# A change to a kernel

A Trainium2 kernel in raw Bass. Each change is traced through the code before it is run; then its result is given, and at the end why.

## The inputs

The reference program's inputs, by name, type and shape:

~~~text
x: float32 [32, 64, 128]
ctx_1024: float32 [32, 64, 128]
fside_BxSx3_0: float32 [32, 64, 3]
L0_attn_gain: float32 []
L0_attn_w_q: float32 [128, 128]
L0_attn_w_k: float32 [128, 128]
L0_attn_w_v: float32 [128, 128]
L0_attn_w_o: float32 [128, 128]
L0_xattn_Wq: float32 [128, 128]
L0_xattn_bq: float32 [128]
L0_xattn_Wk: float32 [128, 128]
L0_xattn_bk: float32 [128]
L0_xattn_Wv: float32 [128, 128]
L0_xattn_bv: float32 [128]
L0_xattn_Wo: float32 [128, 128]
L0_xattn_bo: float32 [128]
L0_ffn_w_gate: int32 [384, 128]
L0_ffn_w_up: int32 [384, 128]
L0_ffn_w_down: int32 [128, 384]
L1_attn_w_q: float32 [128, 128]
L1_attn_s_q: float32 []
L1_attn_b_q: float32 [128]
L1_attn_w_k: float32 [128, 128]
L1_attn_s_k: float32 []
L1_attn_b_k: float32 [128]
L1_attn_w_v: float32 [128, 128]
L1_attn_s_v: float32 []
L1_attn_b_v: float32 [128]
L1_attn_w_o: float32 [128, 128]
L1_attn_s_o: float32 []
L1_attn_b_o: float32 [128]
L1_xattn_Wq: float32 [128, 128]
L1_xattn_bq: float32 [128]
L1_xattn_Wk: float32 [128, 128]
L1_xattn_bk: float32 [128]
L1_xattn_Wv: float32 [128, 128]
L1_xattn_bv: float32 [128]
L1_xattn_Wo: float32 [128, 128]
L1_xattn_bo: float32 [128]
L1_xattn_P: float32 [16, 16]
L1_ffn_w_gate: float32 [384, 128]
L1_ffn_w_up: float32 [384, 128]
L1_ffn_w_down: float32 [128, 384]
L2_attn_w_attn: float32 [128, 384]
L2_attn_w_proj: float32 [128, 128]
L2_xattn_ln_m_g: float32 [128]
L2_xattn_ln_m_b: float32 [128]
L2_xattn_ln_l_g: float32 [128]
L2_xattn_ln_l_b: float32 [128]
L2_xattn_Wq: float32 [128, 1024]
L2_xattn_Wkv: float32 [128, 2048]
L2_xattn_Wout: float32 [1024, 128]
L2_ffn_base_w: float32 [128, 128]
L2_ffn_base_b: float32 [128]
L2_ffn_lora_A: float32 [8, 128, 16]
L2_ffn_lora_B: float32 [8, 16, 128]
L2_ffn_router_w: float32 [8, 128]
L2_ffn_router_b: float32 [8]
L3_attn_Wq: float32 [128, 128]
L3_attn_Wk: float32 [128, 128]
L3_attn_Wv: float32 [128, 128]
L3_attn_conv_q: float32 [128, 4]
L3_attn_conv_k: float32 [128, 4]
L3_attn_conv_v: float32 [128, 4]
L3_attn_Wb: float32 [128, 4]
L3_attn_fir_s: float32 [128, 3]
L3_attn_fir_m: float32 [128, 15]
L3_attn_fir_l: float32 [128, 64]
L3_attn_gW1: float32 [2688, 256]
L3_attn_gb1: float32 [256]
L3_attn_gW2: float32 [256, 20]
L3_attn_gb2: float32 [20]
L3_attn_log_tau: float32 [4]
L3_attn_eps_logit: float32 [4, 5]
L3_attn_norm_w: float32 [32]
L3_attn_Wo: float32 [128, 128]
L3_xattn_Wq: float32 [128, 128]
L3_xattn_bq: float32 [128]
L3_xattn_Wk: float32 [128, 128]
L3_xattn_bk: float32 [128]
L3_xattn_Wv: float32 [128, 128]
L3_xattn_bv: float32 [128]
L3_xattn_Wo: float32 [128, 128]
L3_xattn_bo: float32 [128]
L3_ffn_router_w: float32 [128, 8]
L3_ffn_w1: float32 [8, 128, 128]
L3_ffn_w2: float32 [8, 128, 128]
L3_ffn_shared_gate_up: float32 [128, 256]
L3_ffn_shared_down: float32 [128, 128]
L3_ffn_shared_gate_w: float32 [128, 1]
~~~

## The kernel

This version passes the check below. Parts that the changes do not touch are left out, as marked.

~~~python
from contextlib import ExitStack
import numpy as np
import concourse.bass as bass
from concourse import mybir
ALU = mybir.AluOpType
ACT = mybir.ActivationFunctionType
AX = mybir.AxisListType.X
F32 = mybir.dt.float32
I32 = mybir.dt.int32
P = 128
SEQ = 64
B = 32
# ... lines 13 to 15 left out
TS = 2
ST = TS * P
# ... lines 18 to 31 left out
def constants():
# ... lines 33 to 35 left out
    c["ident"] = (i == j)
# ... lines 37 to 67 left out
    at, n = {}, 0
    for name, w in widths:
        at[name] = (n, w)
# ... lines 71 to 98 left out
    def up(self, name=None):
        self.n += 1
        if name:
            self.also(name)
        return self.sem, 1
# ... lines 104 to 106 left out
    def at(self, name, stream=None):
        return self.sem, self.known[(*self.label, (stream or self.stream).round, name)] if self.known else 1
# ... lines 109 to 131 left out
def decoder(nc, x, ctx_in, coords, const_d, aw_d, raw_d, intw_d, cw_d, stat_d, fd_d, out, known):
    es = ExitStack()
    with es:
# ... lines 135 to 138 left out
        X = sb("X", [P, NT, P])
# ... lines 140 to 156 left out
        T, A, V, G, S = nc.tensor, nc.scalar, nc.vector, nc.gpsimd, nc.sync
# ... lines 158 to 163 left out
        for s, st in enumerate(streams):
# ... lines 165 to 197 left out
        ident = cc("ident")
# ... lines 199 to 243 left out
        def vector_prologue():
# ... lines 245 to 253 left out
            V.tensor_reduce(s9[:, :], w9, AX, ALU.max, apply_absolute_value=True).then_inc(*v.up())
# ... lines 255 to 257 left out
            V.tensor_reduce(SM[:, 0:4], sq4, AX, ALU.add).then_inc(*v.up("l0a.sums"))
# ... lines 259 to 328 left out
        def tensor_prologue():
# ... lines 330 to 332 left out
            for k in range(4):
                if k >= 2:
                    T.wait_ge(*a.at(f"ctx.columns{k - 2}"))
                for j in range(4):
                    m = T.transpose(PS[k % 2][:, 0, j * P:(j + 1) * P], ctok[:, 4 * k + j, :], ident)
# ... lines 338 to 340 left out
            for w in range(9):
                m = T.transpose(PS[1][:, 1 + w // 4, (w % 4) * P:(w % 4 + 1) * P], q9t[:, w, :], ident)
            m.then_inc(*p.up("l1f.weights_t"))
            T.wait_ge(*v.at("l0a.weights"))
            for w in range(4):
                m = T.transpose(PS[0][:, 1, w * P:(w + 1) * P], sq4[:, w, :], ident)
            m.then_inc(*p.up("l0a.weights_t"))
            T.wait_ge(*a.at("ctx.normed"))
            for k in range(4, 8):
                T.wait_ge(*a.at(f"ctx.columns{k - 2}"))
                for j in range(4):
                    m = T.transpose(PS[k % 2][:, 0, j * P:(j + 1) * P], cnt[:, 4 * (k - 4) + j, :], ident)
                m.then_inc(*p.up(f"ctx.columns{k}"))
        def scalar_prologue():
# ... lines 355 to 357 left out
            for k in range(4):
                A.wait_ge(*p.at(f"ctx.columns{k}"))
                A.copy(CT[:, 4 * k * P:4 * (k + 1) * P], PS[k % 2][:, 0, :]).then_inc(*a.up(f"ctx.columns{k}"))
# ... lines 361 to 365 left out
            for k in range(3):
                n = min(4, 9 - 4 * k)
                A.copy(L1F[:, 4 * k:4 * k + n, :],
                       PS[1][:, 1 + k, 0:n * P].rearrange("p (w d) -> p w d", d=P)).then_inc(*a.up())
            A.wait_ge(*p.at("l0a.weights_t"))
            A.copy(L0A[:, :, :], PS[0][:, 1, :].rearrange("p (w d) -> p w d", d=P)).then_inc(*a.up())
            for k in range(4, 8):
                A.wait_ge(*p.at(f"ctx.columns{k}"))
                A.copy(CN[:, 4 * (k - 4) * P:4 * (k - 3) * P], PS[k % 2][:, 0, :]).then_inc(*a.up(f"ctx.columns{k}"))
# ... lines 375 to 401 left out
        def pool_norm(st, k, factor=1.0, eps=1e-5):
# ... lines 403 to 412 left out
        def keep_clock(st, bank, first, second):
            for _ in range(second if st.s else first):
                T.matmul(st.ps[:, bank, 0:ST], lhsT=ident, rhs=CC[:, 0:ST], start=True, stop=True)
        def tensor_norm(st, k, early=()):
# ... lines 417 to 424 left out
            for j in range(TS):
                m = T.transpose(st.ps[:, 0, j * P:(j + 1) * P], st.xn[:, j, :], ident)
            m.then_inc(*st.pe.up(f"{k}.xt"))
            yield
        def scalar_norm(st, k, early=()):
# ... lines 430 to 433 left out
            A.copy(st.xt[:, :], st.ps[:, 0, 0:ST]).then_inc(*st.act.up(f"{k}.xt"))
            yield
        def tensor_values(st, k, src, weight, bank):
# ... lines 437 to 441 left out
            m.then_inc(*st.pe.up(f"{k}.values"))
        def scalar_values(st, k, bank):
            A.wait_ge(*st.pe.at(f"{k}.values"))
            for g in range(2):
                rows = slice(64 * g, 64 * g + 64)
                A.copy(st.vo[rows, :, g, :, 0:HD],
                       st.ps[rows, bank, 0:SQ * SEQ].rearrange("p (n h d) -> p n h d", h=2, d=HD)).then_inc(
                    *st.act.up(f"{k}.values{g}"))
        def vector_softmax(st, k, width, E):
            v = st.dve
            for r in range(GR):
# ... lines 453 to 458 left out
                V.tensor_reduce(mx, sc3, AX, ALU.max).then_inc(*v.up())
# ... lines 460 to 464 left out
        def scalar_softmax(st, k, parts, scale):
            def kept(u, r):
                A.wait_ge(*u.pe.at(f"{k}.turned{r}"))
                A.copy(parts(u)[1][:, 512 * r:512 * r + 512], u.ps[:, r, :]).then_inc(*u.act.up(f"{k}.turned{r}"))
            E = parts(st)[0]
# ... lines 470 to 480 left out
        def tensor_softmax(st, k, parts, weigh, lag):
            E = parts(st)[0]
            for r in range(GR):
                yield
                T.wait_ge(*st.act.at(f"{k}.exps{r}"))
                for n in range(4):
                    m = T.transpose(st.ps[:, r, n * P:(n + 1) * P], E[:, (4 * r + n) * P:(4 * r + n + 1) * P], ident)
# ... lines 488 to 532 left out
        def tensor_features(st, k):
            yield
            T.wait_ge(*st.dve.at(f"{k}.weighed"))
            for j in range(TS):
                m = T.transpose(st.ps[:, 1, j * P:(j + 1) * P], st.on[:, j, :], ident)
# ... lines 538 to 551 left out
        def tensor_attention(st, k, w, src, mix=False, rope=False):
# ... lines 553 to 607 left out
        def scalar_attention(st, k, w, masks=None, mix=None, rope=False, scale_v=1.0, own=False):
# ... lines 609 to 650 left out
        def vector_attention(st, k, w, masks=None, mix=None, rope=None, scale_o=1.0):
# ... lines 652 to 677 left out
                    V.wait_ge(*v.now())
                    V.tensor_tensor(rq[:, 0, :, :], rq[:, 0, :, :], rq[:, 1, :, :], ALU.add).then_inc(
                        *v.up(f"{k}.rotated"))
                    yield
                    V.wait_ge(*v.now())
                    for n, (dst, mask) in enumerate(((qm, "parity"), (km, "pair"))):
                        V.tensor_scalar(dst[:, :, 0, :], rq[:, 0, n, :].rearrange("p (q t) -> p q t", q=SQ),
                                        cc(mask)[:, 0:1], None, ALU.mult).then_inc(*v.up(f"{k}.operands" if n else None))
                else:
                    for h in range(2):
                        o = masks + 2 * h
                        V.tensor_scalar(qm[:, :, h, :], ps[:, 0, 0:ST].rearrange("p (q t) -> p q t", q=SQ),
                                        MASKS[:, o:o + 1], MASKS[:, o + 1:o + 2], ALU.mult, ALU.add).then_inc(
                            *v.up(f"{k}.operands" if h else None))
            yield
            yield from vector_softmax(st, k, SEQ, E)
            yield from vector_weigh(st, k, None)
            yield
            yield
            V.wait_ge(*st.pool.at(f"{k}.xb"))
            yield from vector_project(st, k, scale_o, st.xb[:, :, :])
            yield
        def pool_attention(st, k, w):
            yield from pool_norm(st, k)
            G.wait_ge(*st.dve.at(f"{k}.xn1"))
            G.tensor_tensor(st.xb[:, :, :], st.x[:, :, :], bc(w(f"{k}_bo"), 1, TS), ALU.add).then_inc(
                *st.pool.up(f"{k}.xb"))
            for _ in range(5):
                yield
        def tensor_l0_attention(st):
            k, ps, ar = "L0a", st.ps, st.ar
            w = L0A[:, :, :].rearrange("p w d -> p (w d)")
            qf = ar[:, 0:512].rearrange("p (j n) -> p j n", j=TS)
            vt, mm = ar[:, 1024:1024 + ST], ar[:, 2048:2560]
            g4 = ar[:, 1536:2048].rearrange("p (a b n) -> p a b n", a=2, b=2)
            yield from tensor_norm(st, k)
            T.wait_ge(*st.act.at(f"{k}.xt"))
            for j in range(TS):
                T.matmul(ps[:, j, 0:2 * P], lhsT=st.xt[:, j * P:(j + 1) * P], rhs=w[:, 0:2 * P], start=True, stop=True)
            T.matmul(ps[:, 2, 0:ST], lhsT=w[:, 2 * P:3 * P], rhs=st.xt[:, :], start=True, stop=True).then_inc(
                *st.pe.up(f"{k}.qkv"))
            yield
            yield
            keep_clock(st, 3, 3, 3)
            yield
            T.wait_ge(*st.dve.at(f"{k}.qk"))
            for q in range(SQ):
                rows = slice(SEQ * (q % 2), SEQ * (q % 2) + SEQ)
                m = T.matmul(ps[:, q % 2, (q // 2) * P:(q // 2 + 1) * P], lhsT=qf[rows, q // 2, 0:P],
# ... lines 727 to 732 stand in the diff
            for q in range(SQ):
                m = T.matmul(ps[:, 3, q * P:(q + 1) * P], lhsT=g4[:, q % 2, q // 2, :], rhs=w[:, 3 * P:4 * P],
                             start=True, stop=True)
            m.then_inc(*st.pe.up(f"{k}.mixed"))
            yield
            T.wait_ge(*st.act.at(f"{k}.mixed"))
            for q in range(SQ):
                rows = slice(SEQ * (q % 2), SEQ * (q % 2) + SEQ)
                m = T.matmul(ps[rows, 3, (q // 2) * P:(q // 2 + 1) * P], lhsT=vt[:, q * SEQ:(q + 1) * SEQ],
                             rhs=mm[:, q * P:(q + 1) * P], start=True, stop=True)
            m.then_inc(*st.pe.up(f"{k}.out"))
            yield
        def scalar_l0_attention(st):
            k, ps, ar, a = "L0a", st.ps, st.ar, st.act
            sq = ar[:, 512:1024].rearrange("p (j n d) -> p j n d", j=TS, d=HD)
            pq = ps[:, 0:TS, 0:2 * P].rearrange("p j (n d) -> p j n d", d=HD)
            g4 = ar[:, 1536:2048].rearrange("p (a b n) -> p a b n", a=2, b=2)
# ... lines 750 to 756 stand in the diff
            A.activation(g4, g4, ACT.Exp, scale=0.125).then_inc(*a.up(f"{k}.exps"))
            yield
            A.wait_ge(*st.pe.at(f"{k}.mixed"))
            A.copy(ar[:, 2048:2560], ps[:, 3, :]).then_inc(*a.up(f"{k}.mixed"))
            yield
            yield
        def vector_rsqrt(v, y, x_, tmp):
            yi, xi = y.bitcast(I32), x_.bitcast(I32)
            yield
            V.wait_ge(*v.now())
            V.tensor_scalar(yi, xi, 1, None, ALU.logical_shift_right).then_inc(*v.up())
            yield
            V.wait_ge(*v.now())
            V.tensor_scalar(yi, yi, -1, 0x5f3759df, ALU.mult, ALU.add).then_inc(*v.up())
            for _ in range(3):
                yield
                V.wait_ge(*v.now())
                V.tensor_tensor(tmp, y, x_, ALU.mult).then_inc(*v.up())
                yield
                V.wait_ge(*v.now())
                V.scalar_tensor_tensor(tmp, tmp, -0.5, y, ALU.mult, ALU.mult).then_inc(*v.up())
                yield
                V.wait_ge(*v.now())
                V.scalar_tensor_tensor(y, tmp, 1.5, y, ALU.add, ALU.mult).then_inc(*v.up())
            yield
        def vector_l0_attention(st):
            k, ps, ar, v = "L0a", st.ps, st.ar, st.dve
            qk = ar[:, 0:512].rearrange("p (j n d) -> p j n d", j=TS, d=HD)
            sq = ar[:, 512:1024].rearrange("p (j n d) -> p j n d", j=TS, d=HD)
            pq = ps[:, 0:TS, 0:2 * P].rearrange("p j (n d) -> p j n d", d=HD)
            ss = st.sc[:, 64:128].rearrange("p (j n) -> p j n", j=TS)
            g4 = ar[:, 1536:2048].rearrange("p (a b n) -> p a b n", a=2, b=2)
            mx = st.sc[:, 128:132].rearrange("p (a b) -> p a b", a=2)
            yield from vector_norm(st, k)
            yield
            V.wait_ge(*st.act.at(f"{k}.squares"))
            V.tensor_reduce(ss, sq, AX, ALU.add).then_inc(*v.up())
            yield
            yield from vector_rsqrt(v, st.sc[:, 256:320], st.sc[:, 64:128], st.sc[:, 320:384])
            V.wait_ge(*v.now())
            V.tensor_tensor(st.sc[:, 64:128], st.sc[:, 64:128], st.sc[:, 256:320], ALU.mult).then_inc(*v.up())
            yield
            V.wait_ge(*v.now())
            V.tensor_scalar(ss, ss, float(1 / np.sqrt(HD)), 1e-4, ALU.mult, ALU.add).then_inc(*v.up())
            yield
            V.wait_ge(*v.now())
            V.reciprocal(ss, ss).then_inc(*v.up())
            yield
            V.wait_ge(*v.now())
# ... lines 806 to 812 left out
            V.tensor_reduce(mx, g4, AX, ALU.max).then_inc(*v.up())
# ... lines 814 to 818 left out
            V.tensor_reduce(mx, g4, AX, ALU.add).then_inc(*v.up())
# ... lines 820 to 892 left out
        def scalar_part_a(st):
            for i in range(NITER):
# ... lines 895 to 902 left out
                A.copy(XT[:, st.cols], st.ps[:, 0, 0:ST]).then_inc(*st.act.up("L1f.xt"))
                yield
        def vector_part_a(st):
            v = st.dve
            for i in range(NITER):
# ... lines 908 to 915 left out
                V.tensor_reduce(st.sc[:, 4:5], XT[:, st.cols], AX, ALU.max, apply_absolute_value=True).then_inc(*v.up())
# ... lines 917 to 938 left out
        bank = [PS[n // 4][:, n % 4, :] for n in range(8)]
# ... lines 940 to 949 left out
        def scalar_cross_weights(name, first):
# ... lines 951 to 953 left out
            for b in range(2):
                for g in range(2):
                    A.copy(heads[:, b, g, :, :], bank[3 + 2 * g + b].rearrange("p (c d) -> p c d", d=P)).then_inc(
                        *main.act.up(f"{name}.kept" if b and g else None))
        def tensor_scales(name, most):
            p, v, n = main.pe, main.dve, most.shape[1]
            T.wait_ge(*v.at(f"{name}.most"))
            for j in range(n):
                m = T.transpose(bank[7][0:1, j * P:(j + 1) * P], most[:, j:j + 1], ident)
# ... lines 963 to 966 left out
        def vector_scales(name, n, dst, factor=None):
# ... lines 968 to 970 left out
            V.tensor_reduce(top[:, 0:n], bank[7][0:1, 0:n * P].rearrange("p (a b) -> p a b", a=n), AX,
# ... lines 972 to 983 left out
        def tensor_idle(b, n):
            for _ in range(n):
                T.matmul(bank[b], lhsT=ident, rhs=CC[:, 0:512], start=True, stop=True)
# ... lines 987 to 993 left out
        def tensor_angles(n):
            for j in range(4):
                m = T.transpose(bank[n % 2][0:8, j * P:(j + 1) * P], sc8[:, 4 * n + j, :], ident)
# ... lines 997 to 1017 left out
            tensor_scales("up", AM[:, 12:14])
# ... lines 1019 to 1052 left out
        def scalar_rotation(n):
            for c in range(2):
                A.wait_ge(*main.pe.at(f"rotation{n}{c}"))
                A.copy(ROT[:, c, 512 * n:512 * n + 512], bank[ROTATION[n][c]]).then_inc(*main.act.up(f"rotation{n}{c}"))
        def scalar_angles(n):
            A.wait_ge(*main.pe.at(f"angles{n}"))
            A.copy(XQ[n % 2][0:8, :], bank[n % 2][0:8, :]).then_inc(*main.act.up(f"angles{n}"))
        def scalar_l1_ffn():
# ... lines 1061 to 1076 left out
            for c in range(NC):
                for n in range(6):
                    e = 6 * c + n
                    A.wait_ge(*p.at(f"hidden{e}"))
                    A.copy((U if n < 3 else Gt)[:, n % 3, c * CH:(c + 1) * CH], bank[e % 8]).then_inc(*a.up(f"hidden{e}"))
# ... lines 1082 to 1095 left out
            A.copy(G1S[0:80, :], bank[2][0:80, 0:256]).then_inc(*a.up("gate.sums"))
# ... lines 1097 to 1120 left out
        def vector_l1_ffn():
# ... lines 1122 to 1144 left out
            V.tensor_reduce(AM[:, 12:14], AM[:, 1:11].rearrange("p (a b) -> p a b", a=2), AX, ALU.max).then_inc(
# ... lines 1146 to 1165 left out
            V.tensor_reduce(AM[:, 12:13], AM[:, 1:5], AX, ALU.max).then_inc(*v.up("gated.most"))
# ... lines 1167 to 1180 left out
            V.tensor_reduce(AM[:, 12:13], AM[:, 1:5], AX, ALU.max).then_inc(*v.up("product.most"))
# ... lines 1182 to 1207 left out
        def vector_prepare_c():
# ... lines 1209 to 1214 left out
            V.tensor_reduce(PR5[:, 28:32], PR5[:, 4:24].rearrange("p (h c) -> p h c", c=5), AX, ALU.add).then_inc(*v.up())
# ... lines 1216 to 1274 left out
        def scalar_l2_attention(st):
# ... lines 1276 to 1291 left out
            A.copy(st.ot[:, :], st.ps[:, 1, 0:ST]).then_inc(*a.up(f"{k}.features"))
# ... lines 1293 to 1345 left out
        def tensor_cross(st):
            G2, O2 = (cross_w[:, m:m + 2, :, :].rearrange("p m c d -> p (m c) d") for m in (0, 2))
            for n in range(len(JOBS) + LAG["out"]):
# ... lines 1349 to 1378 left out
                if n == 1:
                    for q in range(SQ):
                        m = T.transpose(st.ps[:, 3, q * P:(q + 1) * P], st.kvt[:, q, :], ident)
                    m.then_inc(*st.pe.up("L2x.tokens"))
                    yield
                for st, j in at_lag(st, n, LAG["turn"]):
                    d = Cross(st, j)
                    T.wait_ge(*st.dve.at(f"{d.name}.shares"))
                    for o in range(0, 4 * P, P):
                        m = T.transpose(d.bank[:, o:o + P], d.buf[:, o:o + P], ident)
# ... lines 1389 to 1401 left out
        def scalar_cross(st):
            for n in range(len(JOBS) + LAG["weigh"]):
                for st, j in at_lag(st, n, LAG["weigh"]):
# ... lines 1405 to 1407 left out
                    A.copy(d.weighed, d.sums.rearrange("p q g t -> p g q t")).then_inc(*st.act.up(f"{d.name}.weighed"))
                    yield
                for st, j in at_lag(st, n, 0):
                    d = Cross(st, j)
                    A.wait_ge(*st.pe.at(f"{d.name}.queries"))
                    A.copy(d.buf.rearrange("p (q g t) -> p q g t", q=2, g=4),
                           d.bank.rearrange("p (g q t) -> p q g t", g=4, q=2)).then_inc(*st.act.up(f"{d.name}.queries"))
                    yield
                for st, j in at_lag(st, n, LAG["turn"]):
                    d = Cross(st, j)
                    A.wait_ge(*st.pe.at(f"{d.name}.turned"))
                    A.copy(d.buf, d.bank).then_inc(*st.act.up(f"{d.name}.turned"))
# ... lines 1420 to 1425 left out
        def vector_cross(st):
            for n in range(len(JOBS) + LAG["out"]):
                for st, j in at_lag(st, n, LAG["turn"]):
# ... lines 1429 to 1431 left out
                    V.tensor_reduce(d.total, d.blocks, AX, ALU.add).then_inc(*v.up())
# ... lines 1433 to 1439 left out
                for st, j in at_lag(st, n, LAG["scores"]):
# ... lines 1441 to 1443 left out
                    V.tensor_reduce(d.most, scores, AX, ALU.max).then_inc(*v.up())
# ... lines 1445 to 1475 left out
        def vector_ranks(v, lg, gt, cnt, ties=None):
# ... lines 1477 to 1484 left out
                V.tensor_tensor(ties, ties, bc(cc("before").rearrange("p (e j) -> p e j", e=NE), 1, TS),
                                ALU.mult).then_inc(*v.up())
# ... lines 1487 to 1491 left out
            V.tensor_reduce(cnt, gt, AX, ALU.add).then_inc(*v.up())
            yield
        def tensor_l2_ffn(st):
# ... lines 1495 to 1507 left out
            for j in range(TS):
                m = T.transpose(ps[:, 0, j * P:(j + 1) * P], ws[:, j, :], ident)
# ... lines 1510 to 1519 left out
        def scalar_l2_ffn(st):
# ... lines 1521 to 1527 left out
            A.copy(st.ar[:, ST:2 * ST], st.ps[:, 0, 0:ST]).then_inc(*st.act.up(f"{k}.shares_t"))
            yield
            yield
        def vector_l2_ffn(st):
# ... lines 1532 to 1542 left out
            V.tensor_reduce(mx, lg, AX, ALU.max).then_inc(*v.up())
# ... lines 1544 to 1553 left out
            V.tensor_reduce(mx, lg, AX, ALU.add).then_inc(*v.up())
# ... lines 1555 to 1561 left out
            V.wait_ge(*v.now())
            V.tensor_tensor(lg, lg, bc(mx, 2, NE), ALU.mult).then_inc(*v.up())
            yield
            V.wait_ge(*v.now())
            for j in range(TS):
                V.tensor_tensor(ws[:, j, :].rearrange("p (e r) -> p e r", e=NE),
                                p3[:, j, 0:P].rearrange("p (e r) -> p e r", e=NE), bc(lg[:, j, :], 2, P // NE),
                                ALU.mult).then_inc(*v.up(f"{k}.shares" if j else None))
            yield
            V.wait_ge(*st.pool.at(f"{k}.xb"))
            V.wait_ge(*st.pe.at(f"{k}.out"))
            V.tensor_tensor(st.x[:, :, :], st.xb[:, :, :], ps[:, 2, 0:ST].rearrange("p (j d) -> p j d", d=P),
                            ALU.add).then_inc(*v.up(f"{k}.x"))
            yield
        def pool_l2_ffn(st):
            k = "L2f"
            yield from pool_norm(st, k)
            G.wait_ge(*st.dve.at(f"{k}.xn1"))
            G.tensor_tensor(st.xb[:, :, :], st.x[:, :, :], bc(wc("L2f_bb"), 1, TS), ALU.add).then_inc(
                *st.pool.up(f"{k}.xb"))
            for _ in range(3):
                yield
        class Delta:
            def __init__(self, st):
                ar, sc, ps = st.ar, st.sc, st.ps
                def pairs(o):
                    return ar[:, o:o + 512].rearrange("p (n k) -> p n k", k=64)
                def chunks(o):
                    return ar[:, o:o + 256].rearrange("p (n k) -> p n k", k=32)
                self.s3 = ar[:, 0:768]
                self.qk = ar[:, 0:512].rearrange("p (c t) -> p c t", c=2)
                self.k_t, self.early_squares = ar[:, 256:512], ar[:, 0:1024]
                self.th = ar[:, 768:1536]
                self.yv, self.pc = chunks(1024), chunks(1280)
                self.paths = ar[:, 1536:2816].rearrange("p (j c n) -> p j c n", j=TS, c=5)
                self.bv, self.wv = ar[:, 2816:3072].rearrange("p (j n) -> p j n", j=TS), chunks(2816)
                self.vp = ar[:, 3072:3072 + SQ * (SEQ + 1)].rearrange("p (q t) -> p q t", q=SQ)
                self.v_t = self.vp[:, :, 1:SEQ + 1]
                self.gram, self.lt = pairs(3584), pairs(4096)
                self.fir = [ar[:, o:o + 512] for o in (3584, 4608)]
                self.up = [pairs(4608 + 512 * n) for n in range(5)]
                self.acc, self.pcw = ar[:, 5120:5632], pairs(5120)
                self.g32 = pairs(7168)
                self.tc, self.tt, self.ttw = chunks(7680), chunks(7936), pairs(8192)
                self.zv = self.tc
                self.xtp = st.kvt[:, :, 0:SEQ + 3]
                self.beta, self.dd, self.br = (sc[:, o:o + 8].rearrange("p (h j) -> p h j", j=TS) for o in (8, 48, 56))
                self.ss, self.rr = (sc[:, o:o + 16].rearrange("p (k h j) -> p k h j", k=2, j=TS) for o in (16, 32))
                self.ddw = sc[:, 608:624].rearrange("p (n g) -> p n g", g=2)
# ... lines 1611 to 1617 stand in the diff
                self.halves = [slice(64 * b, 64 * b + 64) for b in range(2)]
        def filter_taps():
            one = [(0, s) for s in range(3)] + [(2, s) for s in (0, *range(2, 13), *range(13, 64, 2))]
            two = [(1, s) for s in range(15)] + [(2, s) for s in (1, *range(14, 64, 2))]
            assert len(one) == len(two) == 41
            return list(zip(one, two))
        def tensor_l3_attention(st):
            k, ps, sc, d = "L3a", st.ps, st.sc, Delta(st)
            p, a, v = st.pe, st.act, st.dve
            taps = filter_taps()
            def products(name, bank, lhs, rhs, width=32):
                for n in range(8):
                    for rows in d.halves:
                        m = T.matmul(ps[rows, bank, n * width:(n + 1) * width], lhsT=lhs[rows, n, :], rhs=rhs(rows, n),
                                     start=True, stop=True)
                m.then_inc(*p.up(name))
            def filters(count):
                for pair in taps[:count]:
                    for c, (f, shift) in enumerate(pair):
                        K, at = FILTERS[f]
                        first = 0 if shift < 2 else shift
                        o = 0 if f == 2 else ST
                        for r, rows in enumerate(d.halves):
                            out_ = ps[64 * c:64 * c + 64, r, o:o + ST].rearrange("p (q t) -> p q t", q=SQ)
                            tap = (at + K - 1 - shift) * 64
                            starts = shift == (1 if f == 2 and c else 0)
                            if not starts:
                                first = shift
                            m = T.matmul(out_[:, :, first:SEQ], lhsT=FD[rows, tap:tap + 64],
                                         rhs=d.vp[rows, :, first + 1 - shift:SEQ + 1 - shift], start=starts,
                                         stop=(shift == K - 1 or (f == 2 and shift == K - 2)))
                del taps[:count]
                if not taps:
                    m.then_inc(*p.up(f"{k}.fir"))
            yield from tensor_norm(st, k)
            T.wait_ge(*a.at(f"{k}.xt"))
            T.wait_ge(*st.pool.at(f"{k}.padded"))
            for n in range(3):
                for tap in range(4):
                    o = (4 * n + tap) * P
                    m = T.matmul(ps[:, n // 2, (n % 2) * ST:(n % 2 + 1) * ST], lhsT=wc("L3a_cw")[:, o:o + P],
                                 rhs=d.xtp[:, :, tap:tap + SEQ], start=(tap == 0), stop=(tap == 3))
                if n:
                    m.then_inc(*p.up(f"{k}.{'qkv'[n]}"))
            yield
            T.wait_ge(*a.at(f"{k}.xt_tokens"))
            for j in range(TS):
                m = T.matmul(ps[:, 2, j * 4:j * 4 + 4], lhsT=st.xt[:, j * P:(j + 1) * P], rhs=wc("L3a_Wb"),
                             start=True, stop=True)
# ... lines 1667 to 1677 left out
            for j in range(TS):
                m = T.transpose(ps[:, 3, j * P:(j + 1) * P], d.s3[:, 512 + j * P:512 + (j + 1) * P], ident)
# ... lines 1680 to 1701 left out
            for n in range(1, 5):
# ... lines 1703 to 1713 left out
                else:
# ... lines 1715 to 1717 left out
                    for j in range(TS):
                        for r in range(2):
                            o = (2 * j + r) * P
                            T.transpose(ps[:, 0, o:o + P], d.fir[r][:, ST + j * P:ST + (j + 1) * P], ident)
                            m = T.matmul(ps[:, 1, o // 2:o // 2 + 64], lhsT=d.fir[r][:, j * P:(j + 1) * P],
                                         rhs=cc("ident64"), start=True, stop=True)
                    m.then_inc(*p.up(f"{k}.filtered"))
                yield
            T.wait_ge(*v.at(f"{k}.inverse4"))
            T.wait_ge(*v.at(f"{k}.bv"))
            products(f"{k}.y", 2, d.ttw, lambda rows, n: d.bv[rows, n % TS, 32 * (n // TS):32 * (n // TS) + 32])
            yield
            T.wait_ge(*v.at(f"{k}.across"))
            T.wait_ge(*v.at(f"{k}.y"))
            products(f"{k}.z", 3, d.g32, lambda rows, n: d.yv[rows, n, :])
            yield
            T.wait_ge(*v.at(f"{k}.z"))
            products(f"{k}.w", 2, d.ttw, lambda rows, n: d.zv[rows, n, :])
            yield
            T.wait_ge(*v.at(f"{k}.w"))
            T.wait_ge(*v.at(f"{k}.lt"))
            products(f"{k}.delta", 3, d.lt, lambda rows, n: d.wv[rows, n, :])
            yield
            T.wait_ge(*a.at(f"{k}.filtered"))
            for c in range(2):
                T.matmul(ps[:, 1 + c, 0:ST], lhsT=wc("L3a_gW1")[:, c * P:(c + 1) * P], rhs=st.xt[:, :],
                         start=True, stop=False)
            yield
            keep_clock(st, 0, 3, 0)
            yield
            T.wait_ge(*v.at(f"{k}.whole.moments"))
            for j in range(TS):
                m = T.transpose(ps[0:80, 0, j * P:(j + 1) * P], sc[:, 320 + 80 * j:400 + 80 * j], ident)
            m.then_inc(*p.up(f"{k}.moments"))
            yield
            T.wait_ge(*a.at(f"{k}.moments"))
            for c in range(2):
                m = T.matmul(ps[:, 1 + c, 0:ST], lhsT=G1S[0:80, c * P:(c + 1) * P], rhs=d.sT,
                             start=False, stop=True)
            m.then_inc(*p.up(f"{k}.hidden"))
            yield
            T.wait_ge(*a.at(f"{k}.gelu"))
            for j in range(TS):
                out_ = ps[:, 2, ST + j * 32:ST + j * 32 + 20]
                for c in range(2):
                    T.matmul(out_, lhsT=d.hg[:, c * ST + j * P:c * ST + (j + 1) * P],
                             rhs=wc("L3a_gW2")[:, c * 20:(c + 1) * 20], start=(c == 0), stop=False)
                m = T.matmul(out_, lhsT=cc("one_row")[0:1, :], rhs=wc("L3a_gb2")[0:1, :], start=False, stop=True)
            m.then_inc(*p.up(f"{k}.logits"))
            yield
            keep_clock(st, 3, 5, 1)
# ... lines 1769 to 1779 stand in the diff
            T.wait_ge(*v.at(f"{k}.mixture"))
            for j in range(TS):
                m = T.transpose(ps[:, 3, j * P:(j + 1) * P], d.o[:, j * P:(j + 1) * P], ident)
            m.then_inc(*p.up(f"{k}.mixture_t"))
            yield
            T.wait_ge(*a.at(f"{k}.mixture_t"))
            for j in range(TS):
                m = T.matmul(ps[:, 3, ST + j * P:ST + (j + 1) * P], lhsT=st.ot[:, j * P:(j + 1) * P], rhs=wc("L3a_Wo"),
                             start=True, stop=True)
            m.then_inc(*p.up(f"{k}.out"))
            yield
        loads = []
        def table_for(function):
            n = 24 + len(loads)
            loads.append(function)
            A.activation(SM[0:1, n:n + 1], cc("one_row")[0:1, 0:1], function)
        def scalar_l3_attention(st):
            k, ps, sc, d = "L3a", st.ps, st.sc, Delta(st)
            p, a, v, g = st.pe, st.act, st.dve, st.pool
            yield
            A.wait_ge(*p.at(f"{k}.xt"))
            A.copy(d.xtp[:, :, 3:SEQ + 3], ps[:, 0, 0:ST].rearrange("p (q t) -> p q t", q=SQ)).then_inc(*a.up(f"{k}.xt"))
            yield
            A.wait_ge(*a.now())
            A.copy(st.xt[:, :].rearrange("p (q t) -> p q t", q=SQ), d.xtp[:, :, 3:SEQ + 3]).then_inc(
                *a.up(f"{k}.xt_tokens"))
            yield
            A.wait_ge(*p.at(f"{k}.k"))
            A.activation(d.th[:, 0:512], ps[:, 0, :], ACT.Tanh, scale=0.5).then_inc(*a.up(f"{k}.tanh_qk"))
            yield
            A.wait_ge(*p.at(f"{k}.v"))
            A.activation(d.th[:, 512:768], ps[:, 1, 0:ST], ACT.Tanh, scale=0.5).then_inc(*a.up(f"{k}.tanh_v"))
            yield
            A.wait_ge(*p.at(f"{k}.beta"))
            A.activation(d.beta.rearrange("p h j -> p j h"), ps[:, 2, 0:8].rearrange("p (j h) -> p j h", h=4), ACT.Tanh,
                         scale=0.5).then_inc(*a.up(f"{k}.beta"))
            yield
            A.wait_ge(*v.at(f"{k}.twice_qk"))
            A.square(d.acc, d.s3[:, 0:512]).then_inc(*a.up(f"{k}.squares"))
            yield
            A.wait_ge(*v.at(f"{k}.twice_v"))
            A.wait_ge(*g.at(f"{k}.padded"))
            A.activation(d.v_t, d.s3[:, 512:768].rearrange("p (q t) -> p q t", q=SQ), ACT.Copy, scale=0.5).then_inc(
                *a.up(f"{k}.v"))
            yield
            A.wait_ge(*p.at(f"{k}.v_tokens"))
            A.activation(d.paths[:, :, 3, :], ps[:, 3, 0:ST].rearrange("p (j n) -> p j n", j=TS), ACT.Copy,
                         scale=0.5).then_inc(*a.up(f"{k}.path_v"))
            yield
            A.wait_ge(*p.at(f"{k}.grams1"))
            A.copy(d.gram, d.grams[:, :, 64:128]).then_inc(*a.up(f"{k}.gram"))
            A.copy(d.lt, d.grams[:, :, 0:64]).then_inc(*a.up(f"{k}.local"))
            yield
            for n in range(4):
                A.wait_ge(*v.at(f"{k}.turned{n}"))
                for c in range(2):
                    A.activation(d.ttw[:, :, 32 * c:32 * c + 32], d.tt, ACT.Copy, scale=cc("halves")[:, c:c + 1]).then_inc(
                        *a.up(f"{k}.wide{n}" if c else None))
                if n == 3:
                    yield
                    A.wait_ge(*p.at(f"{k}.fir"))
                    A.wait_ge(*v.at(f"{k}.across"))
                    for r in range(2):
                        A.copy(d.fir[r], ps[:, r, :]).then_inc(*a.up(f"{k}.fir{r}"))
                yield
                if n < 3:
                    yield
            yield
            A.wait_ge(*p.at(f"{k}.filtered"))
            for j in range(TS):
                A.copy(d.paths[:, j, 0:2, :].rearrange("p f (r n) -> p f r n", r=2),
                       ps[:, 0, j * ST:(j + 1) * ST].rearrange("p (r f n) -> p f r n", r=2, f=2)).then_inc(*a.up())
            A.copy(d.paths[:, :, 2, :], ps[:, 1, 0:ST].rearrange("p (j n) -> p j n", j=TS)).then_inc(
                *a.up(f"{k}.filtered"))
            yield
            A.wait_ge(*a.now())
            A.square(d.early_squares.rearrange("p (j n) -> p j n", j=TS), d.paths[:, :, 0:4, :].rearrange(
                "p j c n -> p j (c n)")).then_inc(*a.up(f"{k}.early_squares"))
            yield
            for _ in range(4):
                yield
            A.wait_ge(*v.at(f"{k}.path_delta"))
            A.square(d.pr[:, 0:ST].rearrange("p (j n) -> p j n", j=TS), d.paths[:, :, 4, :]).then_inc(
                *a.up(f"{k}.path_squares"))
            yield
            table_for(ACT.Gelu)
            yield
            A.wait_ge(*p.at(f"{k}.moments"))
            A.copy(d.sT, ps[0:80, 0, 0:ST]).then_inc(*a.up(f"{k}.moments"))
            yield
            A.wait_ge(*p.at(f"{k}.hidden"))
            for c in range(2):
                A.activation(d.hg[:, c * ST:(c + 1) * ST], ps[:, 1 + c, 0:ST], ACT.Gelu,
                             bias=wc("L3a_gb1")[:, c:c + 1]).then_inc(*a.up(f"{k}.gelu" if c else None))
            yield
            table_for(ACT.Exp)
            yield
# ... lines 1877 to 1883 stand in the diff
            A.copy(st.ot[:, :], ps[:, 3, 0:ST]).then_inc(*a.up(f"{k}.mixture_t"))
            yield
            yield
        def vector_l3_attention(st):
            one = slice(st.s, st.s + 1)
            k, ps, sc, d = "L3a", st.ps, st.sc, Delta(st)
            p, a, v, b = st.pe, st.act, st.dve, st.dve
            def mask(n, name, mark=None):
                V.wait_ge(*a.at(f"{k}.gram"))
                V.tensor_tensor(d.up[n], d.gram, bc(cc(name), 1, 8), ALU.mult).then_inc(*v.up(f"{k}.{mark or f'mask{n}'}"))
            def vector_head_norms():
                for u in (st,):
                    yield
                    V.wait_ge(*u.dve.at(f"{k}.norms"))
                yield from vector_rsqrt(b, SC[:, one, 32:48], SC[:, one, 16:32], SC[:, one, 256:272])
                V.reciprocal(SC[:, one, 48:56], SC[:, one, 24:32]).then_inc(*b.up())
                yield
                V.wait_ge(*b.now())
                V.tensor_tensor(SC[:, one, 48:56], SC[:, one, 48:56], SC[:, one, 8:16], ALU.mult).then_inc(*b.up())
                V.tensor_tensor(SC[:, one, 56:64], SC[:, one, 40:48], SC[:, one, 8:16], ALU.mult).then_inc(*b.up())
                yield
                V.wait_ge(*b.now())
                ddw = SC[:, one, 608:624].rearrange("p s (n g) -> p s n g", g=2)
                V.tensor_tensor(ddw, bc(SC[:, one, 48:56], 3, 2), bc(bc(cc("halves"), 1, 8), 1, 1), ALU.mult).then_inc(
                    *b.up(f"{k}.whole.norms"))
                yield
            def vector_norm_moments():
                squares, norms = (SC[:, one, 320:480].rearrange("p s (n m) -> p s n m", m=4)[:, :, :, m] for m in (1, 3))
                for u in (st,):
                    yield
                    V.wait_ge(*u.dve.at(f"{k}.moments"))
                yield from vector_rsqrt(b, SC[:, one, 112:152], squares, SC[:, one, 152:192])
                V.wait_ge(*b.now())
                V.tensor_tensor(norms, squares, SC[:, one, 112:152], ALU.mult).then_inc(*b.up(f"{k}.whole.moments"))
                yield
            def vector_path_shares():
                lh = SC[:, one, 64:104].rearrange("p s (n c) -> p s n c", c=5)
                mx = SC[:, one, 104:112]
                yield
                V.wait_ge(*a.at(f"{k}.whole.exps"))
                V.tensor_reduce(mx, lh, AX, ALU.add).then_inc(*b.up())
                yield
                V.wait_ge(*b.now())
                V.reciprocal(mx, mx).then_inc(*b.up())
                yield
                V.wait_ge(*b.now())
                mh = mx.rearrange("p s (j h) -> p s j h", j=TS)
                V.tensor_tensor(mh, mh, bc(bc(PR5[:, 24:28], 1, TS), 1, 1), ALU.mult).then_inc(*b.up())
                yield
# ... lines 1933 to 1986 left out
            def moments(s_, c, src, mark=None, **kw):
                V.tensor_reduce(stt[:, :, 4 * c.start:4 * c.stop, s_], src, AX, ALU.add, **kw).then_inc(*v.up(mark))
# ... lines 1989 to 2014 left out
                else:
                    V.tensor_tensor(d.ttw, d.ttw, ps[:, 3, :].rearrange("p (n k) -> p n k", k=64),
                                    ALU.subtract).then_inc(*v.up(f"{k}.inverse4"))
                yield
            V.wait_ge(*p.at(f"{k}.y"))
            V.tensor_copy(d.yv, d.bank[2]).then_inc(*v.up(f"{k}.y"))
            yield
            V.wait_ge(*a.at(f"{k}.filtered"))
            moments(0, early, path_heads(early))
            yield
            V.wait_ge(*p.at(f"{k}.z"))
            V.tensor_tensor(d.zv, d.bank[3], dd8, ALU.mult).then_inc(*v.up(f"{k}.z"))
            moments(2, early, path_heads(early), apply_absolute_value=True)
            yield
            V.wait_ge(*p.at(f"{k}.w"))
            V.tensor_tensor(d.wv, d.yv, d.bank[2], ALU.subtract).then_inc(*v.up(f"{k}.w"))
            yield
            V.wait_ge(*a.at(f"{k}.early_squares"))
            moments(1, early, d.early_squares.rearrange("p (j n d) -> p j n d", j=TS, d=32))
            yield
            V.wait_ge(*p.at(f"{k}.delta"))
            for j in range(TS):
                V.tensor_tensor(d.paths[:, j, 4, :].rearrange("p (h d) -> p h d", h=4),
                                ps[:, 3, 0:256].rearrange("p (h j d) -> p h j d", h=4, j=TS)[:, :, j, :],
                                bc(d.rr[:, 0, :, j], 2, 32), ALU.mult).then_inc(*v.up(f"{k}.path_delta" if j else None))
            yield
            V.wait_ge(*v.now())
            moments(0, late, path_heads(late))
            moments(2, late, path_heads(late), apply_absolute_value=True)
            yield
            V.wait_ge(*a.at(f"{k}.path_squares"))
            moments(1, late, d.pr[:, 0:ST].rearrange("p (j n d) -> p j n d", j=TS, d=32), mark=f"{k}.moments")
            yield from vector_norm_moments()
            yield
            yield
            yield
            lg = sc[:, 64:104].rearrange("p (j n) -> p j n", j=TS)
            lh = lg.rearrange("p j (h c) -> p j h c", c=5)
            logits = ps[:, 2, ST:ST + 64].rearrange("p (j n) -> p j n", j=TS)[:, :, 0:20].rearrange("p j (h c) -> p j h c", c=5)
            mx = sc[:, 104:112].rearrange("p (j h) -> p j h", j=TS)
            V.wait_ge(*p.at(f"{k}.logits"))
            V.tensor_reduce(mx, logits, AX, ALU.max).then_inc(*v.up())
            yield
            V.wait_ge(*v.now())
            V.tensor_tensor(lh, logits, bc(mx, 3, 5), ALU.subtract).then_inc(*v.up(f"{k}.below"))
            yield from vector_path_shares()
            yield
            V.wait_ge(*v.at(f"{k}.whole.shares"))
            for j in range(TS):
                V.tensor_tensor(d.pr[:, 640 * j:640 * j + 640].rearrange("p (c h d) -> p c h d", c=5, h=4),
# ... lines 2065 to 2070 stand in the diff
                *v.up(f"{k}.mixed_squares"))
            yield from vector_path_rms()
            for u in (st,):
                du = Delta(u)
                V.tensor_tensor(du.o.rearrange("p (n d) -> p n d", d=32), du.mixed.rearrange("p (n d) -> p n d", d=32),
                                bc(u.sc[:, 112:120], 2, 32), ALU.mult).then_inc(*u.dve.up(f"{k}.mixture"))
            yield
            V.wait_ge(*p.at(f"{k}.out"))
            V.tensor_tensor(st.x[:, :, :], st.x[:, :, :], ps[:, 3, ST:2 * ST].rearrange("p (j d) -> p j d", d=P),
                            ALU.add).then_inc(*v.up())
            yield
        def pool_l3_attention(st):
            k, d, g = "L3a", Delta(st), st.pool
            yield
            G.wait_ge(*st.dve.at("L2f.x"))
            G.memset(d.xtp[:, :, 0:3], 0.0).then_inc(*g.up())
            G.memset(d.vp[:, :, 0:1], 0.0).then_inc(*g.up(f"{k}.padded"))
            yield from pool_norm(st, k)
            yield
            yield
            for _ in range(20):
                yield
        def tensor_l3_ffn(st):
            k, ps, ar = "L3f", st.ps, st.ar
            hs, he = ar[:, ST:2 * ST], ar[:, 1024:2048]
            yield from tensor_norm(st, k)
            T.wait_ge(*st.act.at(f"{k}.xt"))
            for j in range(TS):
                m = T.matmul(ps[:, 3, j * 256:j * 256 + NE + 1], lhsT=st.xt[:, j * P:(j + 1) * P], rhs=wc("L3f_in"),
                             start=True, stop=True)
            m.then_inc(*st.pe.up(f"{k}.router"))
            for n in range(2):
                m = T.matmul(ps[:, 2, n * ST:(n + 1) * ST], lhsT=wc("L3f_gu")[:, n * P:(n + 1) * P], rhs=st.xt[:, :],
                             start=True, stop=True)
            m.then_inc(*st.pe.up(f"{k}.shared"))
            yield
            def hidden(n):
                for e in range(4):
                    m = T.matmul(ps[:, e // 2, (e % 2) * ST:(e % 2 + 1) * ST],
                                 lhsT=wc("L3f_w1")[:, (4 * n + e) * P:(4 * n + e + 1) * P], rhs=st.xt[:, :],
                                 start=True, stop=True)
                m.then_inc(*st.pe.up(f"{k}.hidden{n}"))
            def out_(n):
                for j in range(TS):
                    for e in range(4):
                        m = T.matmul(ps[:, 2 + j, e * P:(e + 1) * P], lhsT=he[:, e * ST + j * P:e * ST + (j + 1) * P],
                                     rhs=wc("L3f_w2")[:, (4 * n + e) * P:(4 * n + e + 1) * P], start=True, stop=True)
                    if n:
                        m = T.matmul(ps[:, j, 0:P], lhsT=hs[:, j * P:(j + 1) * P], rhs=wc("L3f_down"),
                                     start=True, stop=True)
# ... lines 2121 to 2152 left out
        def vector_l3_ffn(st):
# ... lines 2154 to 2164 left out
            def vector_expert_ranks():
# ... lines 2166 to 2169 left out
                V.tensor_reduce(sums, lgs, AX, ALU.add).then_inc(*b.up())
# ... lines 2171 to 2182 left out
            def vector_expert_gates():
# ... lines 2184 to 2193 left out
                V.tensor_reduce(SC[:, one, 24:40], SC[:, one, 128:256].rearrange("p s (n k) -> p s n k", k=NE), AX,
# ... lines 2195 to 2223 left out
            V.tensor_reduce(mx, p3[:, :, 0:NE], AX, ALU.max).then_inc(*v.up())
# ... lines 2225 to 2264 left out
        def scalar_part_c(st):
            for i in range(NITER):
                begin(st, "c", i)
                A.copy(st.kvt[:, :, 0:SEQ], CN[:, st.cols].rearrange("p (q t) -> p q t", q=SQ)).then_inc(*st.act.up())
# ... lines 2269 to 2298 left out
def kernel(**inputs):
# ... lines 2300 to 2309 left out
    def pack(table, widths):
        parts = [table[n] for n, _ in widths]
        for p_, (n, w) in zip(parts, widths):
            assert p_.shape == (P, w), (n, p_.shape, w)
        return np.ascontiguousarray(np.concatenate(parts, axis=1))
# ... lines 2315 to 2361 left out
    arrays = {
        "in_x": t["x"].reshape(NTOK, P), "in_ctx": t["ctx_1024"].reshape(NTOK, P),
        "in_coords": t["fside_BxSx3_0"].reshape(NTOK, 3),
        "in_const": np.ascontiguousarray(np.concatenate(list(constants().values()), axis=1)),
# ... lines 2366 to 2376 left out
~~~

## The check

Each version is built for the chip and then run in the instruction-level simulator with its race detector on. The run must end, and the outputs must be finite and agree with the reference within bounds. A version can fail by a data race, a semaphore race, a deadlock, NaN or inf, wrong values, a read of memory that it has not written, or a refusal by the build. The simulator fills memory that was never written with NaN and refuses most reads of bytes that still belong to an earlier tile.

## Change 1, to the kernel above

~~~diff
--- before.py
+++ after.py
@@ -727,6 +727,7 @@
                              rhs=qf[rows, q // 2, P:2 * P], start=True, stop=True)
             m.then_inc(*st.pe.up(f"{k}.scores"))
             yield
+            T.wait_ge(*st.act.at(f"{k}.values"))
             keep_clock(st, 2, 3, 0)
             yield
             T.wait_ge(*st.dve.at(f"{k}.shares"))
@@ -750,7 +751,7 @@
             yield from scalar_norm(st, k)
             A.wait_ge(*st.pe.at(f"{k}.qkv"))
             A.square(sq, pq).then_inc(*a.up(f"{k}.squares"))
-            A.copy(ar[:, 1024:1024 + ST], ps[:, 2, 0:ST]).then_inc(*a.up())
+            A.copy(ar[:, 1024:1024 + ST], ps[:, 2, 0:ST]).then_inc(*a.up(f"{k}.values"))
             yield
             yield
             A.wait_ge(*st.dve.at(f"{k}.below"))
@@ -1611,7 +1612,7 @@
                 self.grams = ps[:, 0:2, :].rearrange("p b (f n) -> p (b f) n", f=4)
                 self.bank = {b: ps[:, b, 0:256].rearrange("p (n k) -> p n k", k=32) for b in (2, 3)}
                 self.pr, self.p4 = ar[:, 3072:4352], ar[:, 1536:2816].rearrange("p (n d) -> p n d", d=32)
-                self.mixed = ps[:, 0, 0:ST]
+                self.mixed = ar[:, 5632:5632 + ST]
                 self.sT, self.hg = ar[0:80, 4352:4352 + ST], ar[:, 4608:5120]
                 self.o, self.sq2 = ar[:, 5120:5376], ar[:, 5376:5632]
                 self.quarters = [slice(32 * b, 32 * b + 32) for b in range(4)]
@@ -1769,11 +1770,6 @@
             for j in range(TS):
                 yield
                 T.wait_ge(*v.at(f"{k}.parts{j}"))
-                for c in range(5):
-                    o = 640 * j + P * c
-                    m = T.matmul(d.mixed[:, j * P:(j + 1) * P], lhsT=ident, rhs=d.pr[:, o:o + P], start=(c == 0),
-                                 stop=(c == 4))
-            m.then_inc(*p.up(f"{k}.mixed"))
             yield
             keep_clock(st, 2, 5, 1)
             yield
@@ -1877,7 +1873,7 @@
             A.wait_ge(*st.dve.at(f"{k}.below"))
             A.activation(sc[:, 64:104], sc[:, 64:104], ACT.Exp).then_inc(*a.up(f"{k}.whole.exps"))
             yield
-            A.wait_ge(*p.at(f"{k}.mixed"))
+            A.wait_ge(*v.at(f"{k}.mixed"))
             A.square(d.sq2, d.mixed).then_inc(*a.up(f"{k}.mixed_squares"))
             yield
             A.wait_ge(*p.at(f"{k}.mixture_t"))
@@ -2065,6 +2061,10 @@
                                 d.paths[:, j, :, :].rearrange("p c (h d) -> p c h d", h=4),
                                 bc(lg[:, j, :].rearrange("p (h c) -> p c h", c=5), 3, 32),
                                 ALU.mult).then_inc(*v.up(f"{k}.parts{j}"))
+            for j in range(TS):
+                V.wait_ge(*v.at(f"{k}.parts{j}"))
+                V.tensor_reduce(d.mixed[:, j * P:(j + 1) * P], d.pr[:, 640 * j:640 * j + 640].rearrange(
+                    "p (c n) -> p n c", c=5), AX, ALU.add).then_inc(*v.up(f"{k}.mixed" if j else None))
             yield
             V.wait_ge(*a.at(f"{k}.mixed_squares"))
             V.tensor_reduce(sc[:, 104:112], d.sq2.rearrange("p (n d) -> p n d", d=32), AX, ALU.add).then_inc(
~~~

### Trace

1. The diff, in order.
 - Tensor L0a: a new wait on act `L0a.values` before `keep_clock(st, 2, 3, 0)`, which writes PSUM bank 2.
 - Scalar L0a: the copy out of bank 2 now publishes `L0a.values`.
 - `Delta.mixed`: moves from PSUM bank 0, columns 0:256, to SBUF `ar[:, 5632:5888]`.
 - Tensor L3a: ten identity matmuls and the PE increment `L3a.mixed` go; the waits on `parts{j}` stay.
 - Scalar L3a: the wait for `mixed` moves from the PE stream to the DVE stream.
 - Vector L3a: two `tensor_reduce` calls over `d.pr` write `d.mixed`, and the second publishes `L3a.mixed`.

2. L0a wait and name. `up(name)` adds one to the count whether or not a name is given, so naming the copy leaves every ACT value unchanged. If `squares` is n, `values` is n+1. Does the new PE wait form a cycle? The ACT queue holds `A.square(sq, pq)` and then the copy, with no wait or yield between. Their common wait is on `qkv`, which PE issued before `scores`. PE has also already passed the wait on `L0a.qk`, whose vector chain starts with a wait on `squares`. The copy therefore needs nothing that PE issues later. No cycle.

3. Bank 2 in L0a. `keep_clock` writes `ps[:, 2, 0:256]` with three matmuls in stream 0 and none in stream 1. The copy reads the same bytes. The new wait puts the matmuls behind that read, so this hunk only adds an order. In stream 1 it is a harmless wait.

4. Place and size of the new `mixed`. `ar` already reaches at least 8192+512 = 8704 columns through `ttw`, so 5888 is within bounds. The neighbours are `acc` and `pcw` at 5120:5632, `o` at 5120:5376, `sq2` at 5376:5632, and `hg` at 4608:5120. All end at or before 5632. `fir[1]` is 4608:5120. `pr` is 3072:4352, `sT` 4352:4608, `g32` from 7168. The only overlap within `Delta` is `up[2]`, with 4608+1024 = 5632 up to 6144.

5. Is `up[2]` still live when `mixed` is written? The `up` tiles are the masked grams of the triangular inverse. The product lines around 1680 to 1713 and the vector lines up to 2014 are left out, so the exact readers are not printed. The printed chain is that `inverse4` is published, then PE issues `y`, `z`, `w` and `delta`, whose operands are `ttw`, `g32`, `lt`, `bv`, `yv`, `zv`, `wv`; none is `up[2]`. The vector queue waits on `p.at("L3a.delta")` and later on `logits` before the first part. The Trainium skill (TensorE) says matmuls start and complete in program order, so any PE read of `up[2]` issued before `delta` has finished. No scalar line printed reads `up`. Vector masks written there precede several `v.now()` waits. The reuse closes.

6. Layout of the reduce. Parts are written as `(c h d)` with c=5, h=4, d=32, so part c sits at 640*j + 128*c. The rearrangement `"p (c n) -> p n c"` of 640 columns gives n=128 with step 1 and c=5 with step 128. Reduction over X sums c.
 - j=0: reads 0:640 of `pr`, writes 5632:5760.
 - j=1: reads 640:1280, writes 5760:5888.
 Output n = 32h+d of token block j is the sum that the five identity matmuls accumulated. The operands are SBUF and one input each, legal for the vector engine. The later view `(n d)` with d=32 gives 8 groups, matching `sc[:, 112:120]`.

7. Same-engine read after write. The Trainium skill (VectorE) warns that the pipeline DRAIN does not make such a read safe. Here `V.wait_ge(*v.at("L3a.parts0"))` precedes the first reduce and the wait on `parts1` precedes the second. With `parts0` = m, `parts1` = m+1, the reduces raise the count to m+2 and m+3, and `L3a.mixed` is m+3. Reaching m+3 includes both reduces, so waiting on it covers both halves.

8. Readers of `mixed`. `A.square(d.sq2, d.mixed)` waits for DVE m+3. Does the vector read for `du.o` have its own order? Vector waits on `L3a.mixed_squares`, which ACT raises only after that square, and this comes before the reduction of `sq2` and `vector_path_rms`. Both reduces are therefore complete before `du.mixed` is read. `vector_path_rms` is among the left-out lines; any read in it also follows this wait.

9. Cross-queue cycle for `mixed`. The vector reduces wait only on the vector's own earlier increments. ACT waits for the vector, then the vector waits for ACT. PE waits for `parts0` and `parts1`, then for `mixture`. No edge returns. `at` is keyed inside each stream, so the same name on another stream does not clash. All printed uses of L3a's `mixed` were changed; `L0a.mixed` still has both its PE and ACT producers.

10. What the removed matmuls ordered. They read `pr`, and their bank 0 write was read by ACT and DVE. Could bank 2 now be hit early by `keep_clock(st, 2, 5, 1)`? The logits in bank 2 are read by the max reduce and by `below`. The share chain waits for those before `parts0`, and PE still waits for both parts. Bank 2's hidden half was read by Gelu, which PE awaited before the logits. This closes.

11. Bank 0 afterwards. Its last reader is now the ACT copy `L3a.moments`, awaited by PE before `hidden`. The next `tensor_norm` transposes write bank 0 much later, on the same PE queue. The next use of `pr` bytes has only vector readers to respect, and those finish before `mixture` and the x update.

12. Numbers. The sum runs in fp32 with five terms instead of PE accumulation, so only rounding can differ. `m` is assigned again before its next `then_inc`, so the removed block leaves no stale name.

13. Weighing. The riskiest new access is the vector write to `ar[:, 5632:5888]` over `up[2]`; the vector waits on `L3a.delta` and `L3a.logits` close it as far as printed lines show. The read in the mixture product is closed by the wait on `L3a.mixed_squares`. The forecast is a pass, with small doubt left by the unprinted inverse and rms lines.

Verdict before the run: it passes the check (chance of passing: 91 in 100).

### Result

The version passed the check.

## Why change 1 passed

A near version failed with a data race:

~~~text
PsumBankConflict: PSUM bank conflict (core 0): PE WRITE(PS0) and the earlier DVE READ(PS0) both use PSUM bank 2, partitions 0-31, and nothing orders them: the earlier instruction is DVE instruction #1388 and engine PE is only synchronized with DVE instructions through #1387.
Prior Instruction I-16320 : DVE TensorReduce wait:S[pe_stream0]>=76 out=[dt.float32@SC_set+104:[[1280, 128], [1, 8]]] in=[dt.float32@PS0_set+1280:[[2048, 128], [32, 2], [5, 4], [1, 5]]] op=AluOpType.max axis=AxisListType.X  update:S[dve_stream0]++1
[cut]
~~~

From that version to this one:

~~~diff
--- before.py
+++ after.py
@@ -1770,4 +1770,5 @@
             for j in range(TS):
                 yield
+                T.wait_ge(*v.at(f"{k}.parts{j}"))
             yield
             keep_clock(st, 2, 5, 1)
~~~

The easiest break is beside the deleted matmuls. PE no longer reads `d.pr`, so `T.wait_ge(*v.at(f"{k}.parts{j}"))` looks useless. Its other work is to hold `keep_clock(st, 2, 5, 1)`, which writes `ps[:, 2, 0:256]`, behind the vector reads of the logits in the same bank. DVE issues `V.tensor_reduce(mx, logits, AX, ALU.max)`, then the subtraction from `logits`, and only later the parts. Waiting for `parts0` and `parts1` therefore covers both reads.

The near version differs only in lacking that wait. Its message pairs a PE write with DVE #1388 on bank 2. The printed `op=AluOpType.max`, the input `PS0_set+1280` (bank 2 starts at 1024, plus 256) and the 5-wide rows with strides 32 and 5 are the logits reduce. PE was ordered only through #1387, since its last printed DVE wait before that point is `whole.moments`. The message does not name the PE instruction; it is likely the `keep_clock` matmul. The columns differ, 0:256 against 256 onward, and the rule in the message and the Trainium skill (PSUM) goes by bank and quadrant.

The new SBUF `mixed` is ordered by `parts{j}` before each reduce and by `L3a.mixed` before the ACT square.

On a chip. No chip run of this version is shown, and a pass in the simulator leaves that open.

The trace in hindsight. The forecast was right. Step 10 decided it: it asked whether bank 2 could be hit early by `keep_clock(st, 2, 5, 1)` and closed that with the waits on both parts, the very line the near version lacks. Recounted: `up[2]` is 5632:6144, `mixed` is 5632:5888, and the reduces raise DVE to m+2 and m+3. Step 5 rests partly on left-out inverse lines, and step 8 on the left-out `vector_path_rms`; the pass settles both for the simulator. Step 13 named the reuse of `up[2]` as the riskiest access, whereas the near run shows the bank 2 write to be the fragile one.

To carry over. When a change moves work off PE but keeps its waits, check each wait against the next PE write to PSUM by bank and quadrant, even where the columns differ, because it may still guard another engine's read.
